# A change to a kernel

A Trainium2 kernel in raw Bass. Each change is traced through the code before it is run; then its result is given, and at the end why.

## The inputs

From the reference program:

~~~python
kernel_name = 'mk_conv_preact_d2_conv_nchw256_f6e5a5'
~~~

The reference program's inputs, by name, type and shape:

~~~text
x: float32 [1, 256, 96, 96]
L0_conv_Wq: float32 [256, 256]
L0_conv_bq: float32 [256]
L0_conv_Wk: float32 [256, 256]
L0_conv_bk: float32 [256]
L0_conv_Wv: float32 [256, 256]
L0_conv_bv: float32 [256]
L1_conv_Wc: float32 [256, 256]
L1_conv_bc: float32 [256]
L1_conv_Woff: float32 [4, 2, 256]
L1_conv_boff: float32 [4, 2]
L1_conv_Wwt: float32 [4, 256]
L1_conv_bwt: float32 [4]
~~~

## The kernel

This version passes the check below. Parts that the changes do not touch are left out, as marked.

~~~python
import itertools
from contextlib import ExitStack
import numpy as np
import concourse.bass as bass
from concourse import mybir
F32 = mybir.dt.float32
BF16 = mybir.dt.bfloat16
F32R = mybir.dt.float32r
U32 = mybir.dt.uint32
ALU = mybir.AluOpType
ACT = mybir.ActivationFunctionType
AX_X = mybir.AxisListType.X
ds = bass.ds
P = 128
C, H, W = 256, 96, 96
HW = H * W
CB = C // P
NT = HW // P
GROUPS = 32
PER_GROUP = C // GROUPS
EPS = 1e-5
HEADS = 4
NFLOW = 3 * HEADS
NPROJ = C + NFLOW
LEVELS = 255.0
ROUND = 1.5 * 2.0 ** 23
CHUNK = 512
NCH = HW // CHUNK
QCH = 768
NQ = HW // QCH
QT = QCH // P
CUT = int(0.05 * (H // 2))
SPLITS = 3
ROWS = 32
STACK = SPLITS * ROWS
BLOCKS = 8
THIRD = HW // 3
THIRD_TILES = THIRD // P
def bf16_bits(a):
    u = np.ascontiguousarray(a, np.float32).view(np.uint32).astype(np.uint64)
    return ((u + 0x7FFF + ((u >> 16) & 1)) >> 16).astype(np.uint16)
def from_bits(b):
    return (b.astype(np.uint32) << 16).view(np.float32)
def split3(a):
    out = []
    for _ in range(SPLITS):
        out.append(bf16_bits(a.astype(np.float32)))
        a = a - from_bits(out[-1])
    return out
def high_bits(a):
    u = a.astype(np.float32).view(np.uint32).astype(np.uint64)
    return (((u + 0x7FF + ((u >> 12) & 1)) >> 12) << 12).astype(np.uint32).view(np.float32)
def shape_constants():
# ... lines 54 to 58 left out
    def phase(ab):
        return 2 * np.pi * ((ab[0] * yy + ab[1] * xx) % W) / W
# ... lines 61 to 96 left out
def build(nc, x, WqT, bq, WvT, bv, WpT, bp, out):
# ... lines 98 to 101 left out
    table = nc.dram_tensor("table", (HW + W, 2 * C), F32, kind="Internal").ap()
    with ExitStack() as ctx:
        def sb(name, shape, dt=F32):
            return ctx.enter_context(nc.sbuf_tensor(name, shape, dt))
        def sem(name):
            return ctx.enter_context(nc.semaphore(name))
        ps = ctx.enter_context(nc.psum_tensor("ps", [P, 8, CHUNK], F32))
# ... lines 109 to 116 left out
        def link(eng, ins):
            linked[0] += 1
            ins.then_inc(link_sem, 1)
            eng.wait_ge(link_sem, linked[0])
        def mark(ins):
            linked[0] += 1
            ins.then_inc(link_sem, 1)
            return linked[0]
        col = {}
        def column(name, n=1):
            if name not in col:
                col[name] = (sum(w for _, w in col.values()), n)
            a, w = col[name]
            return small[:, a:a + w]
# ... lines 131 to 138 left out
        with ExitStack() as c0:
            def sb0(name, shape, dt=F32):
                return c0.enter_context(nc.sbuf_tensor(name, shape, dt))
            v = sb0("v", [P, CB, HW])
            pick_mask = sb0("pick_mask", [P, (3 * C + CHUNK) // 2])
            pick = pick_mask[:, 0:3 * C // 2].bitcast(BF16).rearrange("p (t c) -> p t c", t=3)
            mask = pick_mask[:, 3 * C // 2:].bitcast(BF16)
            wq = sb0("wq", [P, CB, C])
            wvs = sb0("wvs", [P, CB, C])
            bqs = sb0("bqs", [P, C], BF16)
            ones = sb0("ones", [P, P], BF16)
            with ExitStack() as c1:
                def sb1(name, shape, dt=F32):
                    return c1.enter_context(nc.sbuf_tensor(name, shape, dt))
                ana = sb1("ana", [P, NT, P], BF16)
                wv = sb1("wv", [P, CB, C])
                stats = sb1("stats", [P, CB, NCH, 6])
                mxs = sb1("mxs", [P, CB, NQ])
                mns = sb1("mns", [P, CB, NQ])
                a_ring = [sb1(f"a_ring{i}", [P, QCH]) for i in range(2)]
                t_ring = [sb1(f"t_ring{i}", [P, QCH]) for i in range(2)]
                u_ring = [sb1(f"u_ring{i}", [P, QCH], BF16) for i in range(2)]
                bq_parts = sb1("bq_parts", [3, 3 * P])
                bq3 = sb1("bq3", [3, C])
                bq_rest, bq_sum, bq_row = (t_ring[1][0:3, i * C:(i + 1) * C] for i in range(3))
                bqp = [bq_parts[:, i * P:(i + 1) * P].bitcast(BF16) for i in range(3)]
                qt_ring = [sb1(f"qt_ring{i}", [P, QT, P], BF16) for i in range(2)]
                PIECES = 6
                x_landed = [[sem(f"x_landed{t}{i}") for i in range(PIECES)] for t in range(CB)]
                w_landed = sem("w_landed")
                ana_landed = sem("ana_landed")
                c_landed = sem("c_landed")
                bq_landed = sem("bq_landed")
                stats_done = sem("stats_done")
                mean_in = sem("mean_in")
# ... lines 174 to 183 left out
                abs_free = sem("abs_free")
                minmax_done = sem("minmax_done")
# ... lines 186 to 188 left out
                u_ready = sem("u_ready")
# ... lines 190 to 195 left out
                def q_psum(slot):
                    return ps[:, 2 * slot, 0:QCH // 2].bitcast(BF16)
                PRE_CHUNKS = NQ
                PRE = CB * PRE_CHUNKS
                FOURS = NQ // 4
                assert NCH - PRE_CHUNKS == CB * FOURS
                with nc.Block(no_gpsimd_drain=True) as block:
                    @block.sync
                    def _(sp):
                        n = HW // PIECES
                        for t in range(CB):
                            for i in range(PIECES):
                                sp.dma_start(xs[:, t, i * n:(i + 1) * n], x_c[t][:, i * n:(i + 1) * n]) \
                                    .then_inc(x_landed[t][i], 16)
                                if t == 0 and i == 0:
                                    sp.dma_start(group[:, :], k_["group"]).then_inc(c_landed, 16)
                                    sp.dma_start(ident[:, :], k_["ident"]).then_inc(c_landed, 16)
                        sp.dma_start(wv[:, :, :], WvT.rearrange("(t p) n -> p t n", p=P)).then_inc(w_landed, 16)
                        sp.dma_start(column("bvp"), bv).then_inc(w_landed, 16)
                        sp.dma_start(ana[:, :, :], k_["ana"].bitcast(BF16)).then_inc(ana_landed, 16)
                        sp.dma_start(identb[:, :], k_["identb"].bitcast(BF16)).then_inc(bq_landed, 16)
                        sp.dma_start(wq[:, :, :], WqT.rearrange("(t p) n -> p t n", p=P)).then_inc(bq_landed, 16)
                        sp.dma_start(wp[:, :, :], WpT.rearrange("(t p) n -> p t n", p=P)).then_inc(bq_landed, 16)
                        sp.dma_start(pick, k_["pick"].bitcast(BF16)).then_inc(bq_landed, 16)
                        for r in range(3):
                            sp.dma_start(bq3[r:r + 1, :], bq.rearrange("(a n) -> a n", a=1)).then_inc(bq_landed, 16)
                        sp.dma_start(column("eye3")[0:3, :], k_["ident"][0:3, 0:3]).then_inc(bq_landed, 16)
                        sp.wait_ge(bq_landed, 16 * 8)
                        sp.wait_ge(ana_landed, 16)
                    @block.vector
                    def _(dve):
                        V = nc.vector
                        V.memset(column("one"), 1.0).then_inc(cst_ready, 1)
                        V.memset(column("eps"), EPS).then_inc(cst_ready, 1)
                        V.memset(ones[:, :], 1.0).then_inc(cst_ready, 1)
                        V.memset(bqs[:, :], 0.0).then_inc(cst_ready, 1)
                        V.memset(mask, 0.0).then_inc(cst_ready, 1)
                        per = NCH // PIECES
                        for t in range(CB):
                            for i in range(PIECES):
                                dve.wait_ge(x_landed[t][i], 16)
                                for j in range(i * per, (i + 1) * per):
                                    V.bn_stats(stats[:, t, j, :], xs[:, t, j * CHUNK:(j + 1) * CHUNK]).then_inc(stats_done, 1)
                        dve.wait_ge(stats_done, NCH * CB)
                        for t in range(CB):
                            V.bn_aggr(column("mv")[:, 2 * t:2 * t + 2],
                                      stats[:, t, :, :].rearrange("p a b -> p (a b)")).then_inc(mean_in, 1)
                        dve.wait_ge(mean_in, CB)
                        dve.wait_ge(mean_out, 1)
                        mv = column("mv").rearrange("p (t k) -> p k t", k=2)
                        link(dve, V.tensor_copy(column("mg"), ps[:, 7, 0:2]))
                        link(dve, V.tensor_tensor(column("d"), mv[:, 0, :], column("mg"), ALU.subtract))
                        link(dve, V.tensor_tensor(column("mean"), column("d"), column("d"), ALU.mult))
                        V.tensor_tensor(column("e"), column("mean"), mv[:, 1, :], ALU.add).then_inc(var_in, 1)
                        dve.wait_ge(var_out, 1)
                        V.tensor_scalar(column("var"), ps[:, 7, 2:4], EPS, None, ALU.add).then_inc(std_in, 1)
                        dve.wait_ge(std_out, 1)
                        link(dve, V.reciprocal(column("rstd"), column("std")))
                        V.scalar_tensor_tensor(column("nmr"), column("mg"), -1.0, column("rstd"), ALU.mult, ALU.mult) \
                            .then_inc(norm_ready, 1)
                        dve.wait_ge(w_landed, 32)
                        for t in range(CB):
                            V.tensor_scalar(wvs[:, t, :], wv[:, t, :], column("rstd")[:, t:t + 1], None,
                                            ALU.mult).then_inc(wvs_ready, 1)
                        dve.wait_ge(norm_ready, 1)
                        dve.wait_ge(bvp_out, 1)
                        V.tensor_tensor(column("bvp"), column("bvp"), ps[:, 7, 4:6], ALU.add).then_inc(bvp_ready, 1)
                        for t in range(CB):
                            with dve.Fori(0, NQ // 2) as j:
                                for u in range(2):
                                    dve.wait_ge(abs_ready, j * 2 + (t * NQ + u + 1))
                                    V.tensor_reduce(mxs[:, t, ds(j * 2 + u, 1)], a_ring[u][:, :], AX_X, ALU.max) \
                                        .then_inc(minmax_done, 1)
                                    V.tensor_reduce(mns[:, t, ds(j * 2 + u, 1)], a_ring[u][:, :], AX_X, ALU.min) \
                                        .then_inc(abs_free, 1)
                            dve.wait_ge(minmax_done, NQ * (t + 1))
                            dve.wait_ge(abs_free, NQ * (t + 1))
                            one = slice(t, t + 1)
                            link(dve, V.tensor_reduce(column("mx_")[:, one], mxs[:, t, :], AX_X, ALU.max))
                            link(dve, V.tensor_reduce(column("mn")[:, one], mns[:, t, :], AX_X, ALU.min))
                            link(dve, V.tensor_tensor(column("ptp")[:, one], column("mx_")[:, one], column("mn")[:, one],
                                                      ALU.subtract))
                            link(dve, V.reciprocal(column("rp")[:, one], column("ptp")[:, one]))
                            link(dve, V.tensor_scalar(column("sc")[:, one], column("rp")[:, one],
                                                      LEVELS * (1 + 2.0 ** -22), None, ALU.mult))
                            link(dve, V.scalar_tensor_tensor(column("less_mn")[:, one], column("ptp")[:, one],
                                                             -(0.5 - 2.0 ** -16) / (LEVELS * (1 + 2.0 ** -22)),
                                                             column("mn")[:, one], ALU.mult, ALU.subtract))
                            dve.sem_inc(scale_ready, 1)
                        dve.sem_inc(u_ready, 2)
                        def rounded(n, u):
                            dve.wait_ge(abs_free, n + (CB * NQ + 1))
                            dve.wait_ge(transposed, n + 1)
                            V.tensor_scalar(u_ring[u][:, :], t_ring[u][:, :], ROUND, -ROUND,
                                            ALU.add, ALU.add).then_inc(u_ready, 1)
                        def q_out(n, u):
                            dve.wait_ge(transposed, n + 3)
                            dve.wait_ge(qt_free, n + 1)
                            V.tensor_copy(qt_ring[u][:, :, :].rearrange("p a b -> p (a b)"), q_psum(u)).then_inc(qt_ready, 1)
                        rounded(0, 0)
                        rounded(1, 1)
                        with dve.Fori(1, CB * NQ // 2) as j:
                            for u in range(2):
                                q_out(j * 2 + (u - 2), u)
                                rounded(j * 2 + u, u)
                        for u in range(2):
                            q_out(CB * NQ - 2 + u, u)
                    @block.gpsimd
                    def _(pool):
                        G = nc.gpsimd
                        done = [0]
                        def chain(ins):
                            done[0] += 1
                            ins.then_inc(bias_step, 1)
                            pool.wait_ge(bias_step, done[0])
                        pool.wait_ge(bq_landed, 16 * 8)
                        pool.wait_ge(cst_ready, 5)
                        chain(G.tensor_copy(bqp[0], bq3[:, :]))
                        chain(G.tensor_tensor(bq_rest, bq3[:, :], bqp[0], ALU.subtract))
                        chain(G.tensor_copy(bqp[1], bq_rest))
                        chain(G.tensor_tensor(bq_rest, bq_rest, bqp[1], ALU.subtract))
                        chain(G.tensor_copy(bqp[2], bq_rest))
                        for i in range(3):
                            o = bq_row if i else bq_sum
                            chain(G.tensor_scalar(o, bqp[i], column("eye3")[0:3, i:i + 1], 0.0, ALU.mult, ALU.add))
                            if i:
                                chain(G.tensor_tensor(bq_sum if i == 1 else bqs[0:3, :], bq_sum, bq_row, ALU.add))
                        for t in range(CB):
                            chain(G.tensor_scalar(wp[:, t, C:C + 2 * HEADS], wp[:, t, C:C + 2 * HEADS], W / (W - 1.0), 0.0, ALU.mult, ALU.add))
                        for t in range(CB):
                            pool.wait_ge(scale_ready, t + 1)
                            with pool.Fori(0, NQ // 2) as j:
                                for u in range(2):
                                    n = j * 2 + (t * NQ + u)
                                    pool.wait_ge(abs_ready, n + (CB * NQ + 1))
                                    pool.wait_ge(u_ready, n + 1)
                                    pool.sem_inc(a_seen, 1)
                                    nc.gpsimd.tensor_scalar(t_ring[u][:, :], a_ring[u][:, :], column("less_mn")[:, t:t + 1],
                                                            column("sc")[:, t:t + 1], ALU.add, ALU.mult).then_inc(abs_free, 1)
                    @block.scalar
                    def _(act):
                        S = nc.scalar
                        act.wait_ge(std_in, 1)
                        S.activation(column("std"), column("var"), ACT.Sqrt).then_inc(std_out, 1)
                        def absolute(t, j, u):
                            S.activation(a_ring[u][:, :], xs[:, t, ds(j * (2 * QCH) + u * QCH, QCH)], ACT.Abs,
                                         scale=column("rstd")[:, t:t + 1], bias=column("nmr")[:, t:t + 1]).then_inc(abs_ready, 1)
                        def v_out(n, chunk, ob, slot):
                            act.wait_ge(v_psum, n + 1)
                            S.activation(v[:, ob, ds(chunk * CHUNK, CHUNK)], ps[:, 4 + slot, :], ACT.Identity,
                                         bias=column("bvp")[:, ob:ob + 1]).then_inc(v_free, 1)
                        half = NQ // 2
                        act.wait_ge(norm_ready, 1)
                        absolute(0, 0, 0)
                        absolute(0, 0, 1)
                        act.wait_ge(bvp_ready, 1)
                        for t in range(CB):
                            with act.Fori(0, half - 1) as j:
                                for u in range(2):
                                    n = j * 2 + (t * NQ + u)
                                    act.wait_ge(abs_free, n + 1)
                                    absolute(t, j + 1, u)
                                    v_out(n, j + t * half, u, u)
                            for u in range(2):
                                n = (t + 1) * NQ - 2 + u
                                act.wait_ge(abs_free, n + 1)
                                absolute((t + 1) % CB, 0, u)
                                v_out(n, n // 2, u, u)
                        def two_steps(t, pair):
                            nxt = (t, pair + 1) if pair + 1 < half else (t + 1, 0)
                            for u in range(2):
                                act.wait_ge(abs_free, t * NQ + 2 * pair + u + CB * NQ + 1)
                                absolute(nxt[0], nxt[1], u)
                        for i in range(CB * FOURS):
                            t, j = i // FOURS, i % FOURS
                            two_steps(t, 2 * j)
                            if i > 0:
                                v_out(PRE + i - 1, PRE_CHUNKS + i - 1, 0, 0)
                            if i < CB * FOURS - 1:
                                two_steps(t, 2 * j + 1)
                        v_out(PRE + CB * FOURS - 1, NCH - 1, 0, 0)
                    @block.tensor
                    def _(pe):
                        T = nc.tensor
                        pe.wait_ge(c_landed, 32)
                        pe.wait_ge(mean_in, CB)
                        T.matmul(ps[:, 7, 0:2], group[:, :], column("mv").rearrange("p (t k) -> p k t", k=2)[:, 0, :],
# ... lines 383 to 396 left out
                        def v_unit(n, chunk, ob):
                            pe.wait_ge(v_free, n + 1)
                            for kb in range(CB):
                                m = T.matmul(ps[:, 4 + ob, :], wvs[:, kb, ob * P:(ob + 1) * P],
                                             xs[:, kb, ds(chunk * CHUNK, CHUNK)], start=kb == 0, stop=kb == CB - 1)
                            m.then_inc(v_psum, 1)
# ... lines 403 to 406 left out
                        def turn(n, u):
                            pe.wait_ge(u_ready, n + 3)
                            for i in range(QT):
                                m = T.transpose(q_psum(u)[:, i * P:(i + 1) * P], u_ring[u][:, i * P:(i + 1) * P], identb[:, :])
                            m.then_inc(transposed, 1)
                        def v_quarter(n, chunk, i):
                            if i == 0:
                                pe.wait_ge(v_free, n + 2)
                            h, kb = i // 2, i % 2
                            m = T.matmul(ps[:, 4, h * (CHUNK // 2):(h + 1) * (CHUNK // 2)], wvs[:, kb, 0:P],
                                         xs[:, kb, ds(chunk * CHUNK + h * (CHUNK // 2), CHUNK // 2)], start=kb == 0, stop=kb == 1)
                            if i == 3:
                                m.then_inc(v_psum, 1)
# ... lines 420 to 432 left out
                        def coef_psum(t):
                            return ps[:, 6, t * P:(t + 1) * P]
                        def nothing(t, start):
                            T.matmul(coef_psum(t), mask[:, 0:P], mask[:, 0:P], start=start, stop=not start, skip_group_check=True)
# ... lines 437 to 446 left out
            with ExitStack() as c3:
                SLOTS = 3
# ... lines 449 to 456 left out
                ROUNDS = NCH // 3
                TPC = CHUNK // P
                LAG = 4
                def chunk_of(n):
                    return n % 3 * ROUNDS + n // 3
                def columns(n):
                    return slice(chunk_of(n) * CHUNK, (chunk_of(n) + 1) * CHUNK)
                with ExitStack() as c2:
                    def sb2(name, shape, dt=F32):
                        return c2.enter_context(nc.sbuf_tensor(name, shape, dt))
# ... lines 467 to 502 left out
                EARLY_V = [(12, 5), (13, 7)]
                STEP_V = [(14, 6), (15, 7), (16, 6), (17, 7)]
                LATE_V = EARLY_V + STEP_V
                def late_v_of(n):
                    return max(0, chunk_of(n) - LATE_V[0][0] + 1)
                def spread_banks(n):
                    return (6, 7) if n < NCH - LAG else ((0, 1), (2, 3), (4, 5), (0, 1))[n - (NCH - LAG)]
                def sb3(name, shape, dt=F32):
                    return c3.enter_context(nc.sbuf_tensor(name, shape, dt))
                QUAD = 4 * C
                FLOWS = slice(C, C + 2 * HEADS)
                HEADS_COLS = slice(C, NPROJ)
                SKIP = float(2 ** 20)
                PAIRS = NT // 2
                ON_DVE = [[(k, q) for k in range(HEADS) for q in range(n[k])] for n in ((3, 3, 2, 2), (3, 2, 2, 2))]
                ON_PE = [[(k, q) for k in range(HEADS) for q in range(4) if (k, q) not in mine] for mine in ON_DVE]
                ND = [len(mine) for mine in ON_DVE]
                NP = [len(mine) for mine in ON_PE]
                HALF = 5
                TURNS = []
# ... lines 523 to 527 left out
                PLACE = {a: i for i, a in enumerate(itertools.chain(*TURNS))}
                SIZES = [1, 3, 8] + [12] * 5
                MOST = max(SIZES)
                FIRST = [sum(SIZES[:g]) for g in range(len(SIZES))]
                assert sum(SIZES) == NT
                GROUP_OF = [g for g, n in enumerate(SIZES) for _ in range(n)]
                UP_FRONT = 3
                FLOWS_AHEAD = 20
# ... lines 536 to 554 left out
                DIAGS = 4
                assert max(NP) < 8
                MORE = 4
# ... lines 558 to 561 left out
                DONE_PAIRS = QUAD // (2 * P)
                DONE_GROUPS = PAIRS // DONE_PAIRS
                places += [xs[:, cb, i * QUAD:(i + 1) * QUAD] for i in range(DONE_GROUPS) for cb in range(CB)]
                FIRST_DONE = len(places) - DONE_GROUPS * CB
                JOINS = [2 * DONE_PAIRS * i + 22 for i in range(DONE_GROUPS)]
# ... lines 567 to 618 left out
                PE_SUM, DVE_SUM, TURNED, PROJECT = (0, 1), 2, (3, 4), (5, 6)
                LAST = PAIRS - 1
                LAST_TURNED, LAST_PROJECT = (TURNED[LAST % 2], PE_SUM[0]), (PROJECT[LAST % 2], 7)
                def flow_bank(g):
                    return (1, 4, 5)[g] if g < UP_FRONT else 7
                def added_by(t, n):
                    return PLACE[t, n] + 1
                def last_of_head(t, k):
                    return max(n for n, (head, _) in enumerate(ON_DVE[t % 2]) if head == k)
                def diags_by(t):
                    return (t // 2) * sum(NP) + sum(NP[:t % 2 + 1])
                with nc.Block(no_gpsimd_drain=True) as block:
                    @block.sync
                    def _(sp):
                        sp.dma_start(sel[:, :, :], k_["sel"]).then_inc(sel_landed, 16)
                        sp.dma_start(bias_row[:, :], bp.rearrange("(a n) -> a n", a=1).broadcast_to([P, NPROJ])).then_inc(grid_landed, 16)
                        sp.dma_start(grid[:, :, :], k_["grid"]).then_inc(grid_landed, 16)
                        sp.wait_ge(zeros_ready, 1)
                        sp.dma_start(table[0:W, 0:C], zeros).then_inc(edges_stored, 16)
                        sp.dma_start(table[HW:HW + W, C:2 * C], zeros).then_inc(edges_stored, 16)
                        def store(n):
                            u = n % SLOTS
                            for h in range(2):
                                sp.wait_ge(stage_ready, 2 * n + h + 1)
                                r = chunk_of(n) * CHUNK + h * 2 * P
                                sp.dma_start(table[r + W:r + W + 2 * P, 0:C].rearrange("(a p) c -> p a c", p=P),
                                             stage[u][h]).then_inc(stored[u], 16)
                                sp.dma_start(table[r:r + 2 * P, C:2 * C].rearrange("(a p) c -> p a c", p=P),
                                             stage[u][h]).then_inc(stored[u], 16)
                        for n in range(NCH):
                            store(n)
                        for p in range(LAST):
                            sp.wait_ge(out_ready, p + 1)
                            sp.dma_start(out_c[:, :, p * 2 * P:(p + 1) * 2 * P], xs[:, :, p * 2 * P:(p + 1) * 2 * P]) \
                                .then_inc(written[p // DONE_PAIRS], 16)
                        for i in range(2):
                            sp.wait_ge(out_ready, LAST + 1 + i)
                            here = slice((NT - 2 + i) * P, (NT - 1 + i) * P)
                            sp.dma_start(out_c[:, :, here], xs[:, :, here]).then_inc(written[LAST // DONE_PAIRS], 16)
                        for i in range(DONE_GROUPS):
                            sp.wait_ge(written[i], 16 * (DONE_PAIRS + (i == LAST // DONE_PAIRS)))
                    @block.gpsimd
                    def _(pool):
                        def synthesis(n):
                            nc.gpsimd.dma_start(syn_ring[n % 2][:, :], k_["syn"][:, columns(n)]).then_inc(syn_landed[n % 2], 16)
                        synthesis(0)
                        synthesis(1)
                        nc.gpsimd.memset(zeros, 0.0).then_inc(zeros_ready, 1)
                        pool.wait_ge(grid_landed, 32)
                        nc.gpsimd.tensor_scalar(bias_row[:, FLOWS], bias_row[:, FLOWS], W / (W - 1.0), 0.0, ALU.mult, ALU.add) \
                            .then_inc(bias_row_ready, 1)
                        pool.wait_ge(bias_row_ready, 1)
                        nc.gpsimd.tensor_tensor(grid[:, :, :], grid[:, :, :],
                                                bias_row[:, None, HEADS_COLS].broadcast_to([P, NT, NFLOW]), ALU.add) \
                            .then_inc(grid_ready, 1)
                        for n in range(NCH + LAG):
                            if n + 2 < NCH:
                                pool.wait_ge(parts_ready, 2 * n + 2)
                                synthesis(n + 2)
                            if n < LAG:
                                continue
                            pool.wait_ge(y_ready, n - LAG + 1)
                            here = columns(n - LAG)
                            for cb in range(CB):
                                nc.gpsimd.tensor_tensor(xs[:, cb, here], xs[:, cb, here], v[:, cb, here], ALU.add) \
                                    .then_inc(x1_ready, 1)
                        nc.gpsimd.memset(more[:, :, :], 0.0).then_inc(more_filled, 1)
                        for u in range(len(stored)):
                            pool.wait_ge(stored[u], 64 * (NCH // len(stored)))
                        pool.wait_ge(edges_stored, 32)
                        pool.wait_ge(more_filled, 1)
                        for t in range(NT):
                            if t in FIRST:
                                pool.wait_ge(index_ready, GROUP_OF[t] + 1)
                            for k in range(HEADS):
                                a = place_of[t, k]
                                if earlier[t, k]:
                                    pool.wait_ge(added, added_by(earlier[t, k][0], last_of_head(*earlier[t, k])))
                                    pool.wait_ge(combined, earlier[t, k][0] + 1)
                                elif a >= FIRST_DONE:
                                    pool.wait_ge(written[(a - FIRST_DONE) // CB], 16 * DONE_PAIRS)
                                nc.gpsimd.indirect_dma_start(places[a], None, table,
                                                             bass.IndirectOffsetOnAxis(ap=index[:, t, k:k + 1], axis=0),
                                                             bounds_check=HW + W - 1, oob_is_err=False) \
                                    .then_inc(landed[a], 16)
                    @block.vector
                    def _(dve):
                        V = nc.vector
# ... lines 707 to 713 left out
                        def square_sums(n):
                            for cb in range(CB):
                                dve.wait_ge(sq_ready, 2 * n + cb + 1)
                                if n >= 2:
                                    dve.wait_ge(q_ready, 2 * (n - 2) + 2)
                                V.tensor_tensor(s2_ring[n % 2][cb][:, :], sq_ring[cb][:, :], ps[:, 2 * cb + 1, :],
                                                ALU.add).then_inc(s2_ready, 1)
                        def maxima(n, h):
                            dve.wait_ge(q_ready, 2 * n + h + 1)
                            if n >= 6:
                                dve.wait_ge(m_folded, 4 * (n // 3 - 1))
                            V.tensor_reduce(row_max[n // 3 % 2][:, n % 3, 2 * h:2 * h + 2, :],
                                            ps[:, 4 + h, :].rearrange("p (t g r) -> p t r g", t=2, r=BLOCKS), AX_X, ALU.max) \
                                .then_inc(max_done, 1)
                        def fold(r):
# ... lines 729 to 732 left out
                            for t in range(1, 3):
                                so_far = part[0] if t == 1 else m_f[:, :, :]
                                cut = 3 * t % BLOCKS
                                V.tensor_tensor(m_f[:, :, cut:BLOCKS], so_far[:, :, cut:BLOCKS], part[t][:, :, 0:BLOCKS - cut],
                                                ALU.max).then_inc(m_folded, 1)
                                V.tensor_tensor(m_f[:, :, 0:cut], so_far[:, :, 0:cut], part[t][:, :, BLOCKS - cut:BLOCKS],
                                                ALU.max).then_inc(m_folded, 1)
                                dve.wait_ge(m_folded, 4 * r + 2 * t)
                            link(dve, V.tensor_copy(m_p[:, :, 0, :], m_f[:, :, :]))
# ... lines 742 to 745 left out
                        def product(n):
                            dve.wait_ge(mask_psum, n + 1)
                            if late_v_of(n):
                                dve.wait_ge(late_v_out, late_v_of(n))
                            a = spread_banks(n)[0]
                            V.scalar_tensor_tensor(v[:, :, columns(n)], ps[:, a:a + 2, :], 1.0, v[:, :, columns(n)],
                                                   ALU.add, ALU.mult).then_inc(y_ready, 1)
                        def stat(n):
                            for cb in range(CB):
                                dve.wait_ge(x1_ready, 2 * n + cb + 1)
                                V.bn_stats(stats[:, cb, n, :], xs[:, cb, columns(n)]).then_inc(stats1_done, 1)
# ... lines 757 to 793 left out
                        V.tensor_tensor(wps[:, :, HEADS_COLS], wp[:, :, HEADS_COLS],
                                        column("rstd1")[:, :, None].broadcast_to([P, CB, NFLOW]), ALU.mult).then_inc(wps_ready, 1)
                        dve.wait_ge(wide_ready, 1)
                        for t in range(CB):
                            V.tensor_scalar(mg_wide[:, t, :], ones_row[:, :], column("mg")[:, t:t + 1], None,
                                            ALU.mult).then_inc(wide_ready, 1)
                        dve.wait_ge(grid_ready, 1)
                        def pairs_of(a, i):
                            return a.rearrange("p t (k c) -> p t k c", c=2)[:, :, :, i]
                        def locate(g):
# ... lines 804 to 823 left out
                            V.scalar_tensor_tensor(index[:, t0:t0 + n, :], pairs_of(far[:, r, :], 1), SKIP, row[:, r, :],
                                                   ALU.mult, ALU.add).then_inc(index_ready, 1)
                            V.tensor_tensor(off[:, r, :], low[:, r, :], at, ALU.subtract).then_inc(off_ready, 1)
                        def soften(g):
                            n = SIZES[g]
                            r = slice(0, n)
                            logit = pos[:, r, 2 * HEADS:NFLOW]
                            link(dve, V.tensor_reduce(top[:, r], logit, AX_X, ALU.max))
                            V.tensor_tensor(expo[:, r, :], logit, top[:, r, None].broadcast_to([P, n, HEADS]), ALU.subtract) \
                                .then_inc(expo_in, 1)
                        def weigh(g):
# ... lines 835 to 850 left out
                            V.tensor_reduce(wsum[:, t0:t0 + n], weights[:, t0:t0 + n, :, :].rearrange("p t k q -> p t (k q)"),
                                            AX_X, ALU.add).then_inc(weights_ready, 1)
                        to_all = ps[:, 2, None, HEADS_COLS]
                        def shift(a, b):
                            return V.tensor_tensor(grid[:, a:b, :], to_all.broadcast_to([P, b - a, NFLOW]), grid[:, a:b, :], ALU.add)
# ... lines 856 to 863 left out
                        for t in range(CB):
                            V.tensor_scalar(wps[:, t, 0:C], wp[:, t, 0:C], column("rstd1")[:, t:t + 1], None,
                                            ALU.mult).then_inc(wps_ready, 1)
                        weigh(1)
                        dve.wait_ge(bias_out, 2)
# ... lines 869 to 873 left out
                        def add(t, n):
# ... lines 875 to 885 left out
                            if n == 0:
                                if p >= 1:
                                    dve.wait_ge(added, added_by(t - 2, ND[i] - 1))
                                V.tensor_scalar(to, corner, weight, None, ALU.mult).then_inc(added, 1)
                            else:
                                dve.wait_ge(added, added_by(t, n - 1))
                                V.scalar_tensor_tensor(to, corner, weight, ps[:, DVE_SUM, i * C:(i + 1) * C],
                                                       ALU.mult, ALU.add).then_inc(added, 1)
                        def join(t):
                            p, i = t // 2, t % 2
                            dve.wait_ge(combined, t + 1)
                            dve.wait_ge(added, added_by(t, ND[i] - 1))
                            V.tensor_tensor(sums[p % 2][:, i, :], ps[:, PE_SUM[i], 0:C], sums[p % 2][:, i, :], ALU.add) \
                                .then_inc(joined, 1)
                        def result(p):
                            dve.wait_ge(projected, p + 1)
                            here = xs[:, :, p * 2 * P:(p + 1) * 2 * P]
                            V.tensor_tensor(here, ps[:, PROJECT[p % 2], :].rearrange("p (c n) -> p c n", c=CB), here,
                                            ALU.add).then_inc(out_ready, 1)
# ... lines 905 to 931 left out
                    def _(act):
                        S = nc.scalar
                        def v_out(i):
                            chunk, bank = LATE_V[i]
                            act.wait_ge(late_v_psum, i + 1)
                            S.activation(v[:, 1, chunk * CHUNK:(chunk + 1) * CHUNK], ps[:, bank, :], ACT.Identity,
                                         bias=column("bvp")[:, 1:2]).then_inc(late_v_out, 1)
                        def square(n, cb):
                            act.wait_ge(parts_ready, 2 * n + cb + 1)
                            if n >= 1:
                                act.wait_ge(s2_ready, 2 * (n - 1) + cb + 1)
                            S.activation(sq_ring[cb][:, :], ps[:, 2 * cb, :], ACT.Square, scale=1.0 / HW)
                            S.activation(ps[:, 2 * cb + 1, :], ps[:, 2 * cb + 1, :], ACT.Square, scale=1.0 / HW) \
                                .then_inc(sq_ready, 1)
                        def root(n, cb):
                            act.wait_ge(s2_ready, 2 * n + cb + 1)
                            S.activation(s2_ring[n % 2][cb][:, :], s2_ring[n % 2][cb][:, :], ACT.Sqrt).then_inc(root_ready, 1)
                        def mask_out(r):
                            act.wait_ge(m_turned, r + 1)
                            S.copy(mask[0:SPLITS * BLOCKS, :], ps[0:SPLITS * BLOCKS, 5, 0:CHUNK // 2].bitcast(BF16)) \
                                .then_inc(mask_ready, 1)
                        def leave(n, h):
                            act.wait_ge(x1_turned, 2 * n + h + 1)
                            if h == 0 and n >= SLOTS:
                                act.wait_ge(stored[n % SLOTS], 64 * (n // SLOTS))
                            S.copy(stage[n % SLOTS][h].rearrange("p a c -> p (a c)"), ps[:, 6 + h, :]).then_inc(stage_ready, 1)
                        for i in range(len(EARLY_V)):
# ... lines 959 to 979 left out
                        for n in range(NCH - LAG, NCH):
                            for h in range(2):
                                leave(n, h)
                        act.wait_ge(var1_out, 1)
                        S.activation(column("std"), ps[:, 3, 0:2], ACT.Sqrt, bias=column("eps")).then_inc(std1_out, 1)
                        def tents(g):
                            r = slice(0, SIZES[g])
                            act.wait_ge(off_ready, g + 1)
                            if g > 0:
                                act.wait_ge(weights_ready, g)
                            S.activation(tent[:, 0, r, :], off[:, r, :], ACT.Abs).then_inc(dist_ready, 1)
                            S.activation(tent[:, 1, r, :], off[:, r, :], ACT.Abs, bias=column("one")).then_inc(dist_ready, 1)
                            act.wait_ge(expo_in, g + 1)
                            S.activation(expo[:, r, :], expo[:, r, :], ACT.Exp).then_inc(expo_out, 1)
                            act.wait_ge(dist_ready, 2 * g + 2)
                            S.activation(tent[:, :, r, :], tent[:, :, r, :], ACT.Relu, scale=-1.0, bias=column("one")) \
                                .then_inc(tent_ready, 1)
                        def diags(t):
                            if t in FIRST:
                                act.wait_ge(weights_ready, GROUP_OF[t] + 1)
                            if t >= DIAGS:
                                act.wait_ge(combined, t - DIAGS + 1)
                            for n, (k, q) in enumerate(ON_PE[t % 2]):
                                S.activation(diag[t % DIAGS][n], ident[:, :], ACT.Copy, scale=weights[:, t, k, q:q + 1]) \
                                    .then_inc(diag_ready, 1)
                        def diag_sums(t):
                            if t >= DIAGS:
                                act.wait_ge(projected, (t - DIAGS) // 2 + 1)
                            S.activation(diag_sum[t % DIAGS], ident[:, :], ACT.Copy, scale=wsum[:, t:t + 1]).then_inc(sum_ready, 1)
                        def keep(p):
                            act.wait_ge(turned, p + 1)
                            if p >= 2:
                                act.wait_ge(projected, p - 1)
                            S.copy(sample[p % 2].rearrange("p c n -> p (c n)"), ps[:, TURNED[p % 2], :]).then_inc(sample_ready, 1)
                        for g in range(UP_FRONT):
# ... lines 1015 to 1028 left out
                        for i in range(2):
                            act.wait_ge(turned, LAST + 1 + i)
                            if i == 0:
                                act.wait_ge(projected, LAST - 1)
                            S.copy(sample[LAST % 2][:, :, i * P:(i + 1) * P],
                                   ps[:, LAST_TURNED[i], 0:2 * P].rearrange("p (c n) -> p c n", c=CB)).then_inc(sample_ready, 1)
                    @block.tensor
                    def _(pe):
                        T = nc.tensor
                        def v_unit(i):
                            chunk, bank = LATE_V[i]
                            if i >= 2:
                                pe.wait_ge(late_v_out, i - 1)
                            for kb in range(CB):
                                m = T.matmul(ps[:, bank, :], wvs[:, kb, P:2 * P], xs[:, kb, chunk * CHUNK:(chunk + 1) * CHUNK],
                                             start=kb == 0, stop=kb == CB - 1)
                            m.then_inc(late_v_psum, 1)
                        def parts(n):
                            pe.wait_ge(syn_landed[n % 2], 16 * (n // 2 + 1))
                            for cb in range(CB):
                                if n >= 1:
                                    pe.wait_ge(s2_ready, 2 * (n - 1) + cb + 1)
                                for i in range(2):
                                    m = T.matmul(ps[:, 2 * cb + i, :], stack[:, i, cb * P:(cb + 1) * P], syn_ring[n % 2][:, :],
                                                 start=True, stop=True)
                                m.then_inc(parts_ready, 1)
                        def queries(n, h):
                            pe.wait_ge(root_ready, 2 * n + 2)
                            if n >= 1:
                                pe.wait_ge(max_done, 2 * (n - 1) + h + 1)
                            for i in range(2 * h, 2 * h + 2):
                                o = ps[:, 4 + h, (i % 2) * C:(i % 2 + 1) * C]
                                T.matmul(o, ones[:, :], bqs[:, :], start=True, stop=False)
                                for kb in range(CB):
                                    m = T.matmul(o, s2_ring[n % 2][kb][:, i * P:(i + 1) * P], wq[:, kb, :], start=False,
                                                 stop=kb == CB - 1)
                            m.then_inc(q_ready, 1)
                        def mask_turn(r):
                            pe.wait_ge(m_ready, r + 1)
                            o = ps[0:SPLITS * BLOCKS, 5, 0:CHUNK // 2].bitcast(BF16)
                            for i in range(TPC):
                                m = T.transpose(o[:, i * P:(i + 1) * P], m_p[:, i, :, :].rearrange("p s b -> p (s b)"), identb[:, :])
                            m.then_inc(m_turned, 1)
# ... lines 1072 to 1137 left out
                        def flows(t):
                            g = GROUP_OF[t]
                            i = t - FIRST[g]
                            if i == 0 and g >= UP_FRONT:
                                if g == UP_FRONT:
                                    pe.wait_ge(stage_ready, 2 * NCH)
                                else:
                                    pe.wait_ge(flow_taken, g)
                            for kb in range(CB):
                                m = T.matmul(ps[:, flow_bank(g), i * NFLOW:(i + 1) * NFLOW], xs[:, kb, t * P:(t + 1) * P],
                                             wps[:, kb, C:NPROJ], start=kb == 0, stop=kb == CB - 1)
                            m.then_inc(flow_psum, 1)
                        def broadcast_bias(cols, bank, row):
                            o = ps[:, bank, cols]
                            for kb in range(CB):
                                m = T.matmul(o, mg_wide[:, kb, :], wps[:, kb, cols], start=kb == 0, stop=kb == CB - 1 and not row)
                            if row:
                                m = T.matmul(o, ones_row[0:1, :], bias_row[0:1, cols], start=False, stop=True)
                            m.then_inc(bias_out, 1)
# ... lines 1157 to 1171 left out
                        def combine(t):
                            i = t % 2
                            pe.wait_ge(diag_ready, diags_by(t))
                            if t >= 2:
                                pe.wait_ge(joined, t - 1)
                            for n, (k, q) in enumerate(ON_PE[i]):
                                if n == 0 or ON_PE[i][n - 1][0] != k:
                                    pe.wait_ge(landed[place_of[t, k]], 16 * use_of[t, k])
                                m = T.matmul(ps[:, PE_SUM[i], 0:C], diag[t % DIAGS][n], places[place_of[t, k]][:, q * C:(q + 1) * C],
                                             start=n == 0, stop=n == NP[i] - 1)
                            m.then_inc(combined, 1)
                        def transpose(p):
                            pe.wait_ge(joined, 2 * p + 2)
                            if p >= 2:
                                pe.wait_ge(sample_ready, p - 1)
                            for i in range(2):
                                for cb in range(CB):
                                    a = cb * 2 * P + i * P
                                    m = T.transpose(ps[:, TURNED[p % 2], a:a + P], sums[p % 2][:, i, cb * P:(cb + 1) * P], ident[:, :])
                            m.then_inc(turned, 1)
# ... lines 1192 to 1204 left out
                        def last_transpose(i):
                            pe.wait_ge(joined, NT - 1 + i)
                            if i == 0:
                                pe.wait_ge(sample_ready, LAST - 1)
                            for cb in range(CB):
                                m = T.transpose(ps[:, LAST_TURNED[i], cb * P:(cb + 1) * P], sums[LAST % 2][:, i, cb * P:(cb + 1) * P],
                                                ident[:, :])
                            m.then_inc(turned, 1)
# ... lines 1213 to 1246 left out
def kernel(**inputs):
# ... lines 1248 to 1260 left out
    for name, a in laid.items():
        a = np.ascontiguousarray(a)
        arrays[f"in_{name}_dram"] = a
        args.append(nc.dram_tensor(f"in_{name}_dram", a.shape, _mybir.dt.from_np(a.dtype), kind="ExternalInput").ap())
    args.append(nc.dram_tensor("out_0_dram", (1, C, H, W), _mybir.dt.from_np(np.dtype("float32")),
# ... lines 1266 to 1270 left out
~~~

## The check

Each version is built for the chip and then run in the instruction-level simulator with its race detector on. The run must end, and the outputs must be finite and agree with the reference within bounds. A version can fail by a data race, a semaphore race, a deadlock, NaN or inf, wrong values, a read of memory that it has not written, or a refusal by the build. The simulator fills memory that was never written with NaN and refuses most reads of bytes that still belong to an earlier tile.

## Change 1, to the kernel above

~~~diff
--- before.py
+++ after.py
@@ -23,6 +23,7 @@
 NFLOW = 3 * HEADS
 NPROJ = C + NFLOW
 LEVELS = 255.0
+BIG = float(np.finfo(np.float32).max)
 ROUND = 1.5 * 2.0 ** 23
 CHUNK = 512
 NCH = HW // CHUNK
@@ -155,6 +156,7 @@
                 stats = sb1("stats", [P, CB, NCH, 6])
                 mxs = sb1("mxs", [P, CB, NQ])
                 mns = sb1("mns", [P, CB, NQ])
+                unused = [sb1(f"unused{i}", [P, QCH]) for i in range(2)]
                 a_ring = [sb1(f"a_ring{i}", [P, QCH]) for i in range(2)]
                 t_ring = [sb1(f"t_ring{i}", [P, QCH]) for i in range(2)]
                 u_ring = [sb1(f"u_ring{i}", [P, QCH], BF16) for i in range(2)]
@@ -226,6 +228,8 @@
                     def _(dve):
                         V = nc.vector
                         V.memset(column("one"), 1.0).then_inc(cst_ready, 1)
+                        dve.sem_inc(minmax_done, 1)
+                        dve.sem_inc(abs_free, 1)
                         V.memset(column("eps"), EPS).then_inc(cst_ready, 1)
                         V.memset(ones[:, :], 1.0).then_inc(cst_ready, 1)
                         V.memset(bqs[:, :], 0.0).then_inc(cst_ready, 1)
@@ -260,16 +264,19 @@
                         dve.wait_ge(norm_ready, 1)
                         dve.wait_ge(bvp_out, 1)
                         V.tensor_tensor(column("bvp"), column("bvp"), ps[:, 7, 4:6], ALU.add).then_inc(bvp_ready, 1)
+                        link(dve, V.memset(ps[:, 7, 8:9], ROUND))
                         for t in range(CB):
                             with dve.Fori(0, NQ // 2) as j:
                                 for u in range(2):
                                     dve.wait_ge(abs_ready, j * 2 + (t * NQ + u + 1))
-                                    V.tensor_reduce(mxs[:, t, ds(j * 2 + u, 1)], a_ring[u][:, :], AX_X, ALU.max) \
-                                        .then_inc(minmax_done, 1)
-                                    V.tensor_reduce(mns[:, t, ds(j * 2 + u, 1)], a_ring[u][:, :], AX_X, ALU.min) \
-                                        .then_inc(abs_free, 1)
-                            dve.wait_ge(minmax_done, NQ * (t + 1))
-                            dve.wait_ge(abs_free, NQ * (t + 1))
+                                    dve.wait_ge(minmax_done, j * 2 + (t * NQ + u + 1))
+                                    V.tensor_scalar(unused[0][:, :], a_ring[u][:, :], 1.0, 0.0, ALU.mult, ALU.max,
+                                                    accum_out=mxs[:, t, ds(j * 2 + u, 1)]).then_inc(minmax_done, 1)
+                                    dve.wait_ge(abs_free, j * 2 + (t * NQ + u + 1))
+                                    V.tensor_scalar(unused[1][:, :], a_ring[u][:, :], 1.0, BIG, ALU.mult, ALU.min,
+                                                    accum_out=mns[:, t, ds(j * 2 + u, 1)]).then_inc(abs_free, 1)
+                            dve.wait_ge(minmax_done, NQ * (t + 1) + 1)
+                            dve.wait_ge(abs_free, NQ * (t + 1) + 1)
                             one = slice(t, t + 1)
                             link(dve, V.tensor_reduce(column("mx_")[:, one], mxs[:, t, :], AX_X, ALU.max))
                             link(dve, V.tensor_reduce(column("mn")[:, one], mns[:, t, :], AX_X, ALU.min))
@@ -284,10 +291,10 @@
                             dve.sem_inc(scale_ready, 1)
                         dve.sem_inc(u_ready, 2)
                         def rounded(n, u):
-                            dve.wait_ge(abs_free, n + (CB * NQ + 1))
+                            dve.wait_ge(abs_free, n + (CB * NQ + 2))
                             dve.wait_ge(transposed, n + 1)
-                            V.tensor_scalar(u_ring[u][:, :], t_ring[u][:, :], ROUND, -ROUND,
-                                            ALU.add, ALU.add).then_inc(u_ready, 1)
+                            V.scalar_tensor_tensor(u_ring[u][:, :], t_ring[u][:, :], ROUND, ps[:, 7, 8:9].broadcast_to([P, QCH]),
+                                                   ALU.add, ALU.subtract).then_inc(u_ready, 1)
                         def q_out(n, u):
                             dve.wait_ge(transposed, n + 3)
                             dve.wait_ge(qt_free, n + 1)
@@ -353,18 +360,18 @@
                             with act.Fori(0, half - 1) as j:
                                 for u in range(2):
                                     n = j * 2 + (t * NQ + u)
-                                    act.wait_ge(abs_free, n + 1)
+                                    act.wait_ge(abs_free, n + 2)
                                     absolute(t, j + 1, u)
                                     v_out(n, j + t * half, u, u)
                             for u in range(2):
                                 n = (t + 1) * NQ - 2 + u
-                                act.wait_ge(abs_free, n + 1)
+                                act.wait_ge(abs_free, n + 2)
                                 absolute((t + 1) % CB, 0, u)
                                 v_out(n, n // 2, u, u)
                         def two_steps(t, pair):
                             nxt = (t, pair + 1) if pair + 1 < half else (t + 1, 0)
                             for u in range(2):
-                                act.wait_ge(abs_free, t * NQ + 2 * pair + u + CB * NQ + 1)
+                                act.wait_ge(abs_free, t * NQ + 2 * pair + u + CB * NQ + 2)
                                 absolute(nxt[0], nxt[1], u)
                         for i in range(CB * FOURS):
                             t, j = i // FOURS, i % FOURS
~~~

### Trace

1. The hunks, in order.
 - `BIG` is the largest fp32.
 - `unused`: two SBUF tiles [128, 768] fp32, 3072 B per partition each, 6144 B in all.
 - Two `dve.sem_inc` put 1 into `minmax_done` and 1 into `abs_free` near the start of the first vector stream.
 - `link(dve, V.memset(ps[:, 7, 8:9], ROUND))` writes one fp32 column of PSUM bank 7.
 - The min/max loop: `tensor_reduce` becomes `tensor_scalar` with `accum_out` into `mxs`/`mns`, full output into `unused[0]`/`unused[1]`, with two new waits. The two closing waits rise by 1.
 - `rounded`: its `abs_free` threshold rises by 1, and `tensor_scalar` becomes `scalar_tensor_tensor` with the PSUM column broadcast as second input.
 - Scalar stream: three `abs_free` thresholds rise by 1.

2. Constants: HW = 9216, QCH = 768, NQ = 12, CB = 2, half = 6. The min/max pass has 24 steps, n = 0..23, and the quantising pass another 24.

3. DVE loop, `minmax_done`. At n = 0 the wait is `j*2 + t*NQ + u + 1` = 1, met by the seed. The max instruction then brings it to 2. At n = 1 the wait is 2, so max 0 has finished before max 1 writes `unused[0]`. At n = 11 it is 12; the closing wait is 12 + 1 = 13, the seed plus 12. For t = 1, n = 12 waits for 13, and the close for 25. Each threshold equals all increments issued so far, and none comes from another engine in the printed lines. The write-after-write on `unused[0]` is closed.

4. `abs_free` has the same arithmetic for `unused[1]`: min n waits for n + 1. But the pool also increments this semaphore. Could its increment stand in for a min at n = 23 (24) or at the close (25)? The pool's first step needs `abs_ready` >= 25 and `u_ready` >= 1. `abs_ready` can reach 25 early: act's tail with n = 22 waits for `abs_free` >= 24, which is min 22 done, then issues the 25th `absolute`. That gate alone would leave the close exposed. `u_ready`, however, gets its first increment in `dve.sem_inc(u_ready, 2)`, behind both closing waits. That line keeps the pool out until `abs_free` is 25.

5. Act thresholds. First trip n = 0: wait 2 = seed + min 0, then `absolute(0, 1, 0)` overwrites `a_ring[0]`, which steps 0 read. Middle n = 12: wait 14 = seed + 13 mins. Last n = 23: wait 25 = seed + 24. No off-by-one appears.

6. Act waits only for the min, while the max reads the same `a_ring[u]`. Is the max finished? It is issued ahead of the min on VectorE. The Trainium skill on the VectorE queue describes strict FIFO, and its DRAIN description says the next op does not start until the pipe empties, with the warning that this is no data-visibility fence for read-after-write. The hazard here is a read followed by another engine's write: max's input was consumed before min could stream and complete. No read of max's results rests on this; those wait on `minmax_done` 13 and 25.

7. `two_steps`: t = 0, pair = 0, u = 0 waits for 26 = 25 + first pool step, before `a_ring[0]` is rewritten. The last printed use, t = 1, pair 4, u = 1, waits 12 + 8 + 1 + 24 + 2 = 47 = 25 + 22 pool steps, and its global step is 21, the 22nd. Consistent.

8. `rounded(n, u)` waits for n + 26: n = 0 takes 26, pool step 0; n = 12 takes 38; n = 23 takes 49, the final total. The pool cannot run on over `t_ring`: step n = 2 needs `u_ready` >= 3, given by `rounded(0)`. Startup values 1 and 2 come from the seed of 2. No cycle: pool 0 and 1 run, then rounded 0 and 1, then PE turns.

9. Does the seed reach the waits in time? Both `sem_inc` calls precede every DVE wait on these semaphores in program order. On act, n + 2 counts the seed and min n together, so neither alone can satisfy it. Placement between two memsets changes nothing about `cst_ready`, which still gets five increments.

10. Data of the accumulating forms. `a_ring` holds absolute values, so multiply by 1.0 then max with 0.0 leaves them unchanged; 0.0 is also neutral for a running max. min with `BIG` leaves finite values unchanged, and `BIG` is neutral for a running min. Thus whether scalar two applies per element or seeds the accumulator, the result is the same maximum and minimum. The skill lists `tensor_scalar` with an accumulator output as an existing form; it does not say how the reduce operator is chosen, and the numbers here depend on it being op1. Input, output and accumulator are fp32 in SBUF. Both new waits are on the same engine as the producers and are met by completions, so no stall arises.

11. `unused` has no reader, so unwritten bytes there do not matter. `mxs` and `mns` columns 0..11 are written for each t before the final reductions, behind the 13 and 25 waits.

12. PSUM column `ps[:, 7, 8:9]`. Who else touches bank 7? Columns 0:2, 2:4 and 4:6 are PE results, with the last, bvp, read after `bvp_out`. The memset follows this on DVE, at different bytes. Printed later PE writes go to banks 0 and 2 (`q_psum`), 4 and 5 (v) and 6 (`coef_psum`). `turn` is partly left out, as are some other PE lines; nothing printed writes bank 7 in this block. The memset is fp32, so the 4-byte write rule holds. `link` waits for its completion before any later DVE read; its value is counted at trace time, so later link numbers shift together.

13. Operands of the new `rounded`: in0 is SBUF [128, 768], in1 is PSUM with step 0, output bf16 SBUF. PSUM warnings: VectorE may take at most one tensor input from PSUM, and it takes one. Cross-quadrant SBUF inputs do not arise, since only one is SBUF and all start at partition 0. Arithmetic: (t + ROUND) - ROUND, in the old order, with ROUND = 1.5·2^23 exact in fp32; integers up to 255 fit bf16. The unit-sized column broadcasts to 768, matching in0.

14. Space. Printed tiles: `v` 73728, pick_mask 2560, wq and wvs 4096, bqs 512, ones 256, ana 18432, wv 2048, stats 864, mxs/mns 192, a/t/u rings 15360, bq_parts 1536, bq3 1024, qt_ring 3072: 123680 B. With xs at 73728, wp 2144, and group, ident, identb about 1280, this is about 200832; plus 6144 makes 206976. Against about 212992 usable, roughly 6000 B remain for `small` and other tiles whose declarations are left out. The total cannot be formed exactly; the printed part does not overflow.

15. Weighing. Every raised threshold matches the seeded counts, and the added waits order the scratch writes. The riskiest access is the shared `abs_free` close at 25, closed by `dve.sem_inc(u_ready, 2)` coming after it. Remaining doubt lies in SBUF headroom, the accumulator's operator, and unseen bank 7 uses. The forecast is that the version passes.

Verdict before the run: it passes the check (chance of passing: 82 in 100).

### Result

The version passed the check.

## Why change 1 passed

A near version failed with a data race:

~~~text
RaceCondition: Single-core race (core 0)
WRITE(unused) without proper synchronization with prior op WRITE(unused) which is DVE instruction #55, but this WRITE is only synchronized with DVE instructions through #54.
Prior Instruction I-174 : DVE TensorScalarPtr out=[dt.float32@unused_set:[[768, 128], [1, 768]], dt.float32@mxs_set:R[DVE_tmp_172][[24, 128], [1, 1]]] in=[dt.float32@a_ring0_set:[[768, 128], [1, 768]], 1, 0] op0=AluOpType.mult reverse0=False op1=AluOpType.max reverse1=False apply_transpose=False is_tensor_scalar_addr=False is_scalar_tensor_tensor=False is_tensor_tensor_scan=False negate_second_output=False  update:S[minmax_done]++1
[cut]
~~~

From that version to this one:

~~~diff
--- before.py
+++ after.py
@@ -157,5 +157,5 @@
                 mxs = sb1("mxs", [P, CB, NQ])
                 mns = sb1("mns", [P, CB, NQ])
-                unused = sb1("unused", [P, QCH])
+                unused = [sb1(f"unused{i}", [P, QCH]) for i in range(2)]
                 a_ring = [sb1(f"a_ring{i}", [P, QCH]) for i in range(2)]
                 t_ring = [sb1(f"t_ring{i}", [P, QCH]) for i in range(2)]
@@ -229,4 +229,6 @@
                         V = nc.vector
                         V.memset(column("one"), 1.0).then_inc(cst_ready, 1)
+                        dve.sem_inc(minmax_done, 1)
+                        dve.sem_inc(abs_free, 1)
                         V.memset(column("eps"), EPS).then_inc(cst_ready, 1)
                         V.memset(ones[:, :], 1.0).then_inc(cst_ready, 1)
@@ -268,10 +270,12 @@
                                 for u in range(2):
                                     dve.wait_ge(abs_ready, j * 2 + (t * NQ + u + 1))
-                                    V.tensor_scalar(unused[:, :], a_ring[u][:, :], 1.0, 0.0, ALU.mult, ALU.max,
+                                    dve.wait_ge(minmax_done, j * 2 + (t * NQ + u + 1))
+                                    V.tensor_scalar(unused[0][:, :], a_ring[u][:, :], 1.0, 0.0, ALU.mult, ALU.max,
                                                     accum_out=mxs[:, t, ds(j * 2 + u, 1)]).then_inc(minmax_done, 1)
-                                    V.tensor_scalar(unused[:, :], a_ring[u][:, :], 1.0, BIG, ALU.mult, ALU.min,
+                                    dve.wait_ge(abs_free, j * 2 + (t * NQ + u + 1))
+                                    V.tensor_scalar(unused[1][:, :], a_ring[u][:, :], 1.0, BIG, ALU.mult, ALU.min,
                                                     accum_out=mns[:, t, ds(j * 2 + u, 1)]).then_inc(abs_free, 1)
-                            dve.wait_ge(minmax_done, NQ * (t + 1))
-                            dve.wait_ge(abs_free, NQ * (t + 1))
+                            dve.wait_ge(minmax_done, NQ * (t + 1) + 1)
+                            dve.wait_ge(abs_free, NQ * (t + 1) + 1)
                             one = slice(t, t + 1)
                             link(dve, V.tensor_reduce(column("mx_")[:, one], mxs[:, t, :], AX_X, ALU.max))
@@ -288,5 +292,5 @@
                         dve.sem_inc(u_ready, 2)
                         def rounded(n, u):
-                            dve.wait_ge(abs_free, n + (CB * NQ + 1))
+                            dve.wait_ge(abs_free, n + (CB * NQ + 2))
                             dve.wait_ge(transposed, n + 1)
                             V.scalar_tensor_tensor(u_ring[u][:, :], t_ring[u][:, :], ROUND, ps[:, 7, 8:9].broadcast_to([P, QCH]),
@@ -357,10 +361,10 @@
                                 for u in range(2):
                                     n = j * 2 + (t * NQ + u)
-                                    act.wait_ge(abs_free, n + 1)
+                                    act.wait_ge(abs_free, n + 2)
                                     absolute(t, j + 1, u)
                                     v_out(n, j + t * half, u, u)
                             for u in range(2):
                                 n = (t + 1) * NQ - 2 + u
-                                act.wait_ge(abs_free, n + 1)
+                                act.wait_ge(abs_free, n + 2)
                                 absolute((t + 1) % CB, 0, u)
                                 v_out(n, n // 2, u, u)
@@ -368,5 +372,5 @@
                             nxt = (t, pair + 1) if pair + 1 < half else (t + 1, 0)
                             for u in range(2):
-                                act.wait_ge(abs_free, t * NQ + 2 * pair + u + CB * NQ + 1)
+                                act.wait_ge(abs_free, t * NQ + 2 * pair + u + CB * NQ + 2)
                                 absolute(nxt[0], nxt[1], u)
                         for i in range(CB * FOURS):
~~~

The easiest place to break is the scratch output. All 24 max steps write `unused[0]` and all 24 min steps write `unused[1]`, and nobody reads either.

In the near version both instructions wrote one `unused` with no wait between. The message names I-174, a max writing `unused` and `mxs`, as DVE instruction #55, and the later write as synchronized only through #54. The later write is not named; it is likely the min that follows. The message thus states the rule for DVE: program order on that engine does not count as synchronization for a write over a write.

Two tiles remove the max/min pair. `dve.wait_ge(minmax_done, j * 2 + (t * NQ + u + 1))` then orders each max behind the previous one, and the `abs_free` wait does so for min. The two `sem_inc` seeds let the first waits, for 1, pass. At n = 1 the threshold 2 is the seed plus one completion; the closes are 13 and 25.

The pool also increments `abs_free`, but `dve.sem_inc(u_ready, 2)` stands behind the close at 25, so its counts cannot stand in for a min. The `act` and `rounded` thresholds rise by 1 with the seed, so `act` still waits for min n, and the first `rounded` for 26.

The trace in hindsight. The forecast was right. Steps 3 and 4 decided it, together with the recounts in steps 5, 7 and 8.

Step 12 is wrong in two details. `turn` is printed whole, so it is not partly left out. The code also prints one PE write to bank 7 in this block, the matmul into `ps[:, 7, 0:2]`, so only later printed PE writes avoid that bank. That matmul writes other columns before the memset, so the forecast does not suffer. 

Step 6 cites the DRAIN but leaves out the Trainium skill's further remark that a next op that is not held starts earlier, so its argument for max's read of `a_ring` is thinner than it looks. The checker accepted that access; behaviour on a chip is not run.

Step 14 assumed the shapes of `xs`, `wp`, `group`, `ident` and `identb`, whose declarations are left out, and step 12 could not see every PE line. The pass settles that the space suffices, and in the simulator that the accumulator gives the right maximum and minimum and that the bank 7 column keeps its value.

To carry over. When a reduction is replaced by an elementwise instruction with an accumulator, treat its discarded full output as a real write and order every reuse of that scratch by a completion wait or an explicit drain, even on one engine. If a semaphore is seeded to make the first loop wait pass, recount every other threshold on it and every other engine that increments it.
